# A change to a kernel

A Trainium2 kernel in raw Bass. Each change is traced through the code before it is run; then its result is given, and at the end why.

## The inputs

From the reference program:

~~~python
kernel_name = 'mk_macaron_d2_jaxref_r8_4b9b11'
~~~

The reference program's inputs, by name, type and shape:

~~~text
L0_attn_x: float32 [8, 512, 128]
L0_attn_ln1_g: float32 [128]
L0_attn_ln1_b: float32 [128]
L0_attn_ln2_g: float32 [128]
L0_attn_ln2_b: float32 [128]
L0_attn_Wq: float32 [128, 128]
L0_attn_bq: float32 [128]
L0_attn_Wk: float32 [128, 128]
L0_attn_bk: float32 [128]
L0_attn_Wv: float32 [128, 128]
L0_attn_bv: float32 [128]
L0_attn_Wi: float32 [128, 1]
L0_attn_bi: float32 [1]
L0_attn_Wf: float32 [128, 1]
L0_attn_bf: float32 [1]
L0_attn_Wo: float32 [128, 128]
L0_attn_bo: float32 [128]
L0_attn_W1: float32 [128, 384]
L0_attn_b1: float32 [384]
L0_attn_W2: float32 [384, 128]
L0_attn_b2: float32 [128]
L0_ffn_norm_w: float32 [128]
L0_ffn_w1: float32 [512, 128]
L0_ffn_w3: float32 [512, 128]
L0_ffn_w2: float32 [128, 512]
L0_ffn_gate_w: float32 [8, 128]
L0_ffn_a1: float32 [8, 16, 128]
L0_ffn_b1: float32 [8, 512, 16]
L0_ffn_a3: float32 [8, 16, 128]
L0_ffn_b3: float32 [8, 512, 16]
L0_ffn_a2: float32 [8, 16, 512]
L0_ffn_b2: float32 [8, 128, 16]
L1_attn_Wk: float32 [128, 128]
L1_attn_Wq: float32 [128, 128]
L1_attn_Wv: float32 [128, 128]
L1_attn_Wa: float32 [128, 128]
L1_attn_Wb: float32 [128, 128]
L1_ffn_centroids: float32 [8, 128]
L1_ffn_ln_g: float32 [8, 128]
L1_ffn_ln_b: float32 [8, 128]
L1_ffn_w1: float32 [8, 128, 512]
L1_ffn_b1: float32 [8, 512]
L1_ffn_w2: float32 [8, 512, 128]
L1_ffn_b2: float32 [8, 128]
~~~

## The kernel

This version passes the check below. Parts that the changes do not touch are left out, as marked.

~~~python
from contextlib import ExitStack
import numpy as np
import concourse.bass as bass
from concourse import mybir
F32 = mybir.dt.float32
F32R = mybir.dt.float32r
BF16 = mybir.dt.bfloat16
I32 = mybir.dt.int32
ALU = mybir.AluOpType
ACT = mybir.ActivationFunctionType
AX = mybir.AxisListType.X
P = 128
T = 4
S = P * T
NCH = 8
E = 8
R = 16
J = 4
JM = 3
EPS_LN, EPS_RMS, EPS_DEN = 1e-5, 1e-6, 1e-6
LORA, LEAK = 2.0, 0.01
REGION = NCH * S + P
NT = NCH * S // P + E
EXTRA = E * REGION
NROWS = EXTRA + E * P
STAGES = [("l0f", 0), ("l0a", 0), ("l0f", 1), ("l1f", 0), ("l1a", 0), ("l1f", 1)]
class Sem:
    def __init__(self, sem, per_chunk=1):
        self.sem, self.k = sem, per_chunk
# ... lines 30 to 33 left out
    def __init__(self, c, p, q, count, unit, call, stage):
        self.c, self.p, self.g, self.h = c, p, c + count * call, q + count // unit * call
        self.gs, self.stage = c + count * stage, stage
def step(s, count, unit, lanes, call, stage, body, i=None):
    def item(s):
        if i is None:
            return Item(s, s % unit, s // unit, count, unit, call, stage) if 0 <= s < count else None
        return Item(unit * i + s, s % unit, i + s // unit, count, unit, call, stage)
    body(*[item(s - n) for n in range(lanes)])
def pipeline(eng, count, unit, lanes, call, stage, body, first=0, skip=0, early=()):
    args = (count, unit, lanes, call, stage, body)
    first = max(lanes, unit, first)
    rounds = (count - first) // unit
    for s in range(skip, first):
        step(s, *args)
    with eng.Fori(0, rounds) as i:
        for s in range(first, first + unit):
            step(s, *args, i)
    for s in range(first + unit * rounds, count + lanes - 1):
        for at, run in early:
            if at == s:
                run()
        step(s, *args)
def build(nc, d, out):
    with ExitStack() as ctx:
        def sb(name, shape, dt=F32):
            return ctx.enter_context(nc.sbuf_tensor(name, shape, dt))
        def sem(name, per_chunk=1):
            return Sem(ctx.enter_context(nc.semaphore(name)), per_chunk)
        def tok(ap):
            return ap.rearrange("p (t d) -> p t d", t=T)
        bank = [ctx.enter_context(nc.psum_tensor(f"bank{i}", [P, S], F32)) for i in range(8)]
        x = sb("x", [P, NCH * T, P])
        ident = sb("ident", [P, P]); ident_bf = sb("ident_bf", [P, P], BF16)
# ... lines 68 to 80 left out
        cen = sb("cen", [P, E]); lng = sb("lng", [P, E]); lnb = sb("lnb", [P, E])
        stats = sb("stats", [P, T, 6]); part = sb("part", [P, 4, T]); mv = [sb(f"mv{i}", [P, T, 2]) for i in range(2)]
        sc = [sb(f"sc{i}", [P, 4, T]) for i in range(2)]
        yn = [sb(f"yn{i}", [P, T, P]) for i in range(2)]
        ys = [sb(f"ys{i}", [P, T, P]) for i in range(2)]
        tT = [sb(f"tT{i}", [P, S]) for i in range(2)]
        lg = sb("lg", [P, T, E]); lg2 = sb("lg2", [P, T, E]); gt = sb("gt", [P, T, E]); pr = sb("pr", [P, T, E])
# ... lines 88 to 102 left out
        z, h2, h2T = sb("z", [P, T, P]), sb("h2", [P, T, P]), gab[1][0]
        mpre, mlk, msq, moT = mT[0] + mT[1][:1], wT[0] + wT[1][:1], ua + ud[:1], oT
        stats2 = sb("stats2", [P, T, 6]); mv2 = sb("mv2", [P, T, 2]); part2 = sb("part2", [P, 4, T]); sc2 = sb("sc2", [P, 2, T])
        lower = sb("lower", [P, P]); ones = sb("ones", [P, P]); zrow = sb("zrow", [P, P])
        region = sb("region", [P, E]); one8 = sb("one8", [P, E]); tile_i = sb("tile_i", [P, NT], I32)
        tile_no = sb("tile_no", [P, NT])
        xnT = tT
        oh1 = [sb(f"oh1{i}", [P, T, E]) for i in range(2)]
        inv = [sb(f"inv{i}", [P, T]) for i in range(2)]; invs = sb("invs", [P, T]); ala = sb("ala", [P, T]); alt = sb("alt", [P, T])
        alpha = sb("alpha", [P, NCH * T])
        nxt = sb("nxt", [P, E])
        pos = sb("pos", [P, T, E]); slot = sb("slot", [P, T]); slot_i = [sb(f"slot_i{i}", [P, T], I32) for i in range(4)]
        slots = sb("slots", [P, NCH * T]); oh_all = sb("oh_all", [P, NCH * T, E]); shift = sb("shift", [P, E])
        moved = sb("moved", [P, NCH * T, E]); offs = sb("offs", [P, NCH * T]); out_rows = sb("out_rows", [P, NCH * T], I32)
        cnt = sb("cnt", [P, E]); cnt_i = sb("cnt_i", [P, E], I32); nt_i = sb("nt_i", [P, E], I32); ntf = sb("ntf", [P, E])
        ends = sb("ends", [P, E]); jump = sb("jump", [P, E]); past = sb("past", [P, NT, E]); hop = sb("hop", [P, NT, E])
        tab = sb("tab", [P, 2, NT]); tab_e = sb("tab_e", [P, NT], I32); tab_row = sb("tab_row", [P, NT], I32)
        pad_i = sb("pad_i", [P, E], I32)
        eb2b = sb("eb2b", [P, E, P])
        xin = [sb(f"xin{i}", [P, P]) for i in range(4)]
        xlT = [sb(f"xlT{i}", [P, P]) for i in range(2)]
        hb, hbT = sil, [act_[0][0], act_[0][1]]
        ob = [sb(f"ob{i}", [P, P]) for i in range(4)]
        gslot = [sb(f"gslot{i}", [P, T], I32) for i in range(2)]
        got = [sb(f"got{i}", [P, T, P]) for i in range(2)]
        yn4 = yn + got
        rows_in = nc.dram_tensor("rows_in", [NROWS, P], F32, kind="Internal").ap()
        rows_out = nc.dram_tensor("rows_out", [NT * P, P], F32, kind="Internal").ap()
        yT, zT, pr_, pT = tT, mT[0], [act_[0][0], act_[0][1]], [act_[1][0], act_[1][1]]
        vu = [z, h2]
        mxr = sb("mxr", [P, 2]); nmx = sb("nmx", [P, 2]); rs = sb("rs", [P, 2]); rsi = sb("rsi", [P, T]); tick = sb("tick", [P, 1]); held = sb("held", [P, 3])
        with nc.sbuf_tensor("split", [P, 29 * S], F32R) as split:
# ... lines 135 to 142 left out
        whole = lambda *pairs: [(t[tuple([slice(None)] * len(d[n].shape))], d[n]) for n, t in pairs]
# ... lines 144 to 150 left out
                  (eb2b[:, :, :].rearrange("p e d -> p (e d)"), d["eb2"].to_broadcast([P, E * P]))]
        late_loads = whole(("e1", e1), ("e2", e2)) + [(eb1b[:, :, :].rearrange("p e f -> p (e f)"), d["eb1"].to_broadcast([P, E * J * P]))]
        late_loaded, ffn_loaded, weights_loaded, x0_loaded, x_loaded, x_stored = sem("late_loaded"), sem("ffn_loaded"), sem("weights_loaded"), sem("x0_loaded"), sem("x_loaded"), sem("x_stored")
        zeroed, constants = sem("zeroed"), sem("constants", 8 + 2 * E)
        prod_ready, prod_saved, scaled, spread, weight_high, weight_low = (
            sem("prod_ready"), sem("prod_saved"), sem("scaled"), sem("spread"), sem("weight_high"), sem("weight_low"))
        x_done, bn_done, stats_ready = sem("x_done"), sem("bn_done", 4), sem("stats_ready")
# ... lines 158 to 178 left out
        rank_ready, rank_read, row_steps, rows_ready = (
            sem("rank_ready"), sem("rank_read"), sem("row_steps", 3), sem("rows_ready"))
        scattered = [sem(f"scattered{i}", 16 * T) for i in range(4)]
        gslot_ready, gathered = sem("gslot_ready"), [sem(f"gathered{i}", 16 * T) for i in range(2)]
        arrived = sem("arrived")
        carried_s, carried_g = sem("carried_s"), sem("carried_g")
        routing_reset, inv_steps = sem("routing_reset"), sem("inv_steps", 2)
        ends_ready, tab_steps, tabs_ready, extra_zeroed, padded = sem("ends_ready"), sem("tab_steps", 12), sem("tabs_ready"), sem("extra_zeroed", 16), sem("padded", 16 * E)
        tile_in = [sem(f"tile_in{i}", 16) for i in range(4)]
        tile_T, xlT_saved, hid_ready, hb_ready, hbT_ready, hbT_saved, o_ready, ob_ready = (
            sem(n) for n in ("tile_T", "xlT_saved", "hid_ready", "hb_ready", "hbT_ready", "hbT_saved", "o_ready", "ob_ready"))
        tile_out = [sem(f"tile_out{i}", 16) for i in range(4)]
# ... lines 191 to 196 left out
        STEPS = [(0, 0), (1, 0), (0, 1), (1, 1), (2, 0), (3, 0), (2, 1), (3, 1)]
        LAST = [STEPS.index((j, 1)) + 1 for j in range(J)]
        BH1, BH3, BV, BOUT, BMISC = (0, 1), (2, 3), (4, 5), 6, 7
        zeros8 = zrow[:, :].unsqueeze(1).to_broadcast([P, E, P])
        SPLITS = [(a1s, a1, 1.0), (a3s, a3, 1.0), (w1s, w1, 1.0), (b1s, b1, LORA), (w3s, w3, 1.0), (b3s, b3, LORA)]
        CALLS = sum(kind == "l1f" for kind, _ in STAGES)
        AFTER = {n + 1 for n, (kind, _) in enumerate(STAGES) if kind == "l1f"}
        def expert_of(eng, tile):
            return eng.value_load(tab_e[0:1, bass.ds(tile.c, 1)], min_val=0, max_val=E - 1)
        LANES = {"l0f": 4, "l0a": 6, "l1f": 3, "l1a": 4}
        UNIT = {"l0f": 2, "l0a": 2, "l1f": 4, "l1a": 2}
        def steps_early(stage):
            if stage in (-1, len(STAGES) - 1) or STAGES[stage][0] == "l1f" or STAGES[stage + 1][0] == "l1a":
# ... lines 210 to 219 left out
        def window(eng, row, first, n, most):
            return nc.values_load_multi_w_load_instructions(row[0:1, bass.ds(first, n)], engines=(eng.engine,),
                                                            min_val=0, max_val=most)[1]
# ... lines 223 to 229 left out
        def before_stage(eng, stage):
            if stage in AFTER:
                eng.wait_ge(*ob_ready(NT * (STAGES[stage - 1][1] + 1), ago=1))
            else:
                eng.wait_ge(*x_done(NCH * stage, ago=1))
        def first_chunk(ch):
            return ch.stage == 0 and isinstance(ch.c, int) and ch.c == 0
        def xc(ch):
            return x[:, bass.ds(ch.c * T, T), :]
        def fl(ap):
            return ap.rearrange("p t d -> p (t d)")
        kept_pe, kept_act, kept_dve = [], [], []
        @block.sync
        def _(sp):
            xd = d["x"].rearrange("(n p) d -> p n d", p=P)
            sp.dma_start(x[:, 0:T, :], xd[:, 0:T, :]).then_inc(x0_loaded.sem, 16)
            for dst, src in ffn_loads:
                sp.dma_start(dst, src).then_inc(ffn_loaded.sem, 16)
            sp.dma_start(x[:, T:, :], xd[:, T:, :]).then_inc(x_loaded.sem, 16)
            for dst, src in loads:
                sp.dma_start(dst, src).then_inc(weights_loaded.sem, 16)
            sp.wait_ge(*constants(0))
            sp.dma_start(rows_in[EXTRA:, :].rearrange("(n p) d -> p n d", p=P), zeros8).then_inc(extra_zeroed.sem, 16)
            l0_stages = [n for n, (kind, _) in enumerate(STAGES) if kind == "l0f"]
            if l0_stages:
                sp.wait_ge(*x_done(NCH * l0_stages[-1] + NCH - 1))
            for dst, src in late_loads:
                sp.dma_start(dst, src).then_inc(late_loaded.sem, 16)
            for call in range(CALLS):
                sp.wait_ge(*ends_ready(call))
                for r in window(sp, pad_i, 0, E, EXTRA - P):
                    sp.dma_start(rows_in[bass.ds(r, P), :], zrow[:, :]).then_inc(padded.sem, 16)
                sp.wait_ge(*tabs_ready(call))
                sp.wait_ge(*padded(call))
                for i in range(4):
                    sp.wait_ge(*scattered[i](NCH // 4 * (call + 1), ago=1))
                if call == 0:
                    sp.wait_ge(*extra_zeroed(0))
                def load(t, b, r=None):
                    if r is None:
                        r = sp.value_load(tab_row[0:1, bass.ds(t, 1)], min_val=0, max_val=NROWS - P)
                    sp.dma_start(xin[b][:, :], rows_in[bass.ds(r, P), :]).then_inc(tile_in[b].sem, 16)
                def store(t, b):
                    sp.wait_ge(*ob_ready(t + NT * call))
                    sp.dma_start(rows_out[bass.ds(t * P, P), :], ob[b][:, :]).then_inc(tile_out[b].sem, 16)
                for b in range(4):
                    load(b, b)
                def step(t, b, r=None):
                    if not isinstance(t, int) or t + 4 < NT:
                        sp.wait_ge(*tile_T(t + NT * call))
                        load(t + 4, b, r)
                    if not isinstance(t, int) or t >= 3:
                        store(t - 3, (b + 1) % 4)
                for b in range(4):
                    step(b, b)
                with sp.Fori(0, NT // 4 - 2) as i:
                    starts = window(sp, tab_row, 4 * i + 8, 4, NROWS - P)
                    for b in range(4):
                        step(4 * i + (4 + b), b, starts[b])
                for t in range(NT - 4, NT + 3):
                    step(t, t % 4)
            o = out.rearrange("a s d -> (a s) d").rearrange("(n p) d -> p n d", p=P)
            with sp.Fori(0, NCH) as c:
                sp.wait_ge(*(arrived(c + NCH * (CALLS - 1)) if STAGES[-1][0] == "l1f" else x_done(c + NCH * (len(STAGES) - 1))))
                sp.dma_start(o[:, bass.ds(c * T, T), :], x[:, bass.ds(c * T, T), :]).then_inc(x_stored.sem, 16)
            sp.wait_ge(x_stored.sem, 16 * NCH)
        @block.tensor
        def _(pe):
# ... lines 298 to 478 left out
            def expert(n0, n1, n2, n3):
                e_n1, e_n3 = experts(pe, kept_pe, n0, n3, n1, n3)
                if n1 is not None:
                    p, e = n1.p % 2, e_n1
                    pe.wait_ge(*xlT_saved(n1.g))
                    pe.wait_ge(*hb_ready(n1.g, ago=2))
                    mm(bank[p][:, :], xlT[p][:, :], e1[:, bass.ds(e, 1), :].rearrange("p a f -> p (a f)"),
                       start=True, stop=True).then_inc(hid_ready.sem, 1)
                if n0 is not None:
                    pe.wait_ge(*tile_in[n0.p](n0.h))
                    pe.wait_ge(*xlT_saved(n0.g, ago=2))
                    tr(bank[4 + n0.p % 2][:, 0:P], xin[n0.p][:, :], ident[:, :]).then_inc(tile_T.sem, 1)
                if n2 is not None:
                    p = n2.p % 2
                    pe.wait_ge(*hb_ready(n2.g))
                    pe.wait_ge(*hbT_saved(n2.g, ago=2))
                    for j in range(J):
                        last = tr(bank[2 + p][:, j * P:(j + 1) * P], hb[p][:, j * P:(j + 1) * P], ident[:, :])
                    last.then_inc(hbT_ready.sem, 1)
                if n3 is not None:
                    p, e = n3.p % 2, e_n3
                    pe.wait_ge(*hbT_saved(n3.g))
                    pe.wait_ge(*ob_ready(n3.g, ago=2))
                    for j in range(J):
                        last = mm(bank[6 + p][:, 0:P], hbT[p][:, j * P:(j + 1) * P],
                                  e2[:, bass.ds(e, 1), j, :].rearrange("p a d -> p (a d)"), start=j == 0, stop=j == J - 1)
                    last.then_inc(o_ready.sem, 1)
            def l1_attn(nx, st, pre, main):
                def rows(n):
                    if main is None:
                        return
                    g, p = main.g, main.p
                    if n < T:
                        pe.wait_ge(*exp_done(g, n - 1))
                        mm(bank[n % 2][:, :], zT[p][:, n * P:(n + 1) * P], yT[p][:, :], start=True, stop=True
                           ).then_inc(sc_ready.sem, 1)
                    if 1 <= n <= T:
                        k = (n - 1) % 2
                        pe.wait_ge(*exp_done(g, n))
                        pe.wait_ge(*pT_saved(g, n - 2))
                        transpose4(2 + k, lambda t: pr_[k][:, t * P:(t + 1) * P]).then_inc(pT_ready.sem, 1)
                    if n >= 2:
                        k = n % 2
                        pe.wait_ge(*pT_saved(g, n - 1))
                        pe.wait_ge(*ao_done(g, n - 3))
                        for t in range(T):
                            last = mm(bank[4 + k][:, 0:P], pT[k][:, t * P:(t + 1) * P], vu[p][:, t, :],
                                      start=t == 0, stop=t == T - 1)
                        last.then_inc(ao_ready.sem, 1)
# ... lines 528 to 558 left out
        def _(act):
# ... lines 560 to 664 left out
            def expert(n0, n1, n2, n3):
                e_n0, = experts(act, kept_act, n0, n3, n0)
                if n0 is not None:
                    p, e = n0.p % 2, e_n0
                    act.wait_ge(*tile_T(n0.g))
                    act.wait_ge(*hid_ready(n0.g, ago=2))
                    af(xlT[p][:, :], bank[4 + p][:, 0:P], ACT.Identity, bias=lnb[:, bass.ds(e, 1)], scale=lng[:, bass.ds(e, 1)]
                       ).then_inc(xlT_saved.sem, 1)
                if n2 is not None:
                    p = n2.p % 2
                    act.wait_ge(*hbT_ready(n2.g))
                    act.wait_ge(*o_ready(n2.g, ago=2))
                    af(hbT[p][:, :], bank[2 + p][:, :], ACT.Relu).then_inc(hbT_saved.sem, 1)
            def l1_attn(nx, st, pre, main):
                def rows(n):
                    if main is None:
                        return
                    g = main.g
                    if n < T:
                        k = n % 2
                        act.wait_ge(*nmax_done(g, n + 1))
                        act.wait_ge(*pT_ready(g, n - 1))
                        act.wait_ge(*rsum_done(g, n - 1))
                        af(pr_[k][:, :], bank[k][:, :], ACT.Exp, bias=nmx[:, k:k + 1], accum_out=rs[:, k:k + 1]
                           ).then_inc(exp_done.sem, 1)
                    if 1 <= n <= T:
                        k = (n - 1) % 2
                        act.wait_ge(*pT_ready(g, n))
                        act.wait_ge(*ao_ready(g, n - 2))
                        af(pT[k][:, :], bank[2 + k][:, :], ACT.Copy).then_inc(pT_saved.sem, 1)
                rows(0)
                if pre is not None:
                    act.wait_ge(*transposed(pre.gs))
                    act.wait_ge(*ao_ready(pre.g, ago=2))
                    af(yT[pre.p][:, :], bank[7][:, :], ACT.Copy).then_inc(yT_saved.sem, 1)
                rows(1)
                rows(2)
                rows(3)
                if pre is not None:
                    act.wait_ge(*zT_ready(pre.g))
                    af(zT[pre.p][:, :], bank[7][:, :], ACT.Copy).then_inc(zT_saved.sem, 1)
                rows(4)
                if pre is not None:
                    act.wait_ge(*v_ready(pre.g))
                    af(fl(vu[pre.p]), bank[7][:, :], ACT.Copy).then_inc(v_saved.sem, 1)
# ... lines 710 to 718 left out
        def _(dve):
# ... lines 720 to 751 left out
            def normalise(pre, row, residual, free=None):
                if pre is None:
                    return
                p, yp = pre.p % 2, (yn4 if free else yn)[pre.p]
                dve.wait_ge(*scale_steps(pre.gs))
                dve.wait_ge(*transposed(pre.gs, ago=2))
                if free:
                    dve.wait_ge(*free)
                    v.tensor_tensor(invs[:, :], sc[p][:, 2, :], sc[p][:, 3, :], ALU.mult).then_inc(inv_steps.sem, 1)
                for on, dst, r in ((residual, ys[p], 1), (True, yp, row)):
                    for t in range(T * on):
                        last = v.tensor_scalar(dst[:, t, :], xc(pre)[:, t, :], mv[p][:, t, 0:1], sc[p][:, r, t:t + 1],
                                               ALU.subtract, ALU.mult)
                last.then_inc(normed.sem, 1)
                if free:
                    dve.wait_ge(*inv_steps(pre.g, 1))
                    v.tensor_tensor(inv[p][:, :], invs[:, :], sc[p][:, 1, :], ALU.mult).then_inc(inv_steps.sem, 1)
# ... lines 769 to 787 left out
                    def link(ins, n):
                        ins.then_inc(top2_steps.sem, 1)
                        dve.wait_ge(*top2_steps(g, n))
# ... lines 791 to 850 left out
            def l0_attn(st, pre, gat, nrm, up, dn):
# ... lines 852 to 896 left out
                if dn is not None:
                    dve.wait_ge(*mback_ready(dn.g))
                    dve.wait_ge(*z_added(dn.g))
                    v.tensor_tensor(xc(dn), tok(bank[4][:, :]), xc(dn), ALU.add).then_inc(x_done.sem, 1)
                statistics(st, EPS_LN)
            def route(st, pre, srt):
                normalise(pre, 3, True, scattered[pre.p](pre.h, ago=1) if pre is not None else None)
                if srt is not None:
                    g, p = srt.g, srt.p % 2
                    def link(ins, n):
                        ins.then_inc(top1_steps.sem, 1)
                        dve.wait_ge(*top1_steps(g, n))
# ... lines 909 to 924 left out
                if srt is not None:
# ... lines 926 to 930 left out
                    v.tensor_tensor(nxt[:, :], bank[5][:, T * E:T * E + E], nxt[:, :], ALU.add).then_inc(rank_read.sem, 1)
                    v.tensor_tensor(pos[:, :, :], pos[:, :, :], oh1[p][:, :, :], ALU.mult).then_inc(row_steps.sem, 1)
                    dve.wait_ge(*row_steps(g, 2))
                    v.tensor_reduce(slot[:, :], pos[:, :, :], AX, ALU.add).then_inc(row_steps.sem, 1)
                    dve.wait_ge(*row_steps(g, 3))
                    dve.wait_ge(*scattered[srt.p](srt.h, ago=1))
                    v.tensor_copy(slot_i[srt.p][:, :], slot[:, :]).then_inc(rows_ready.sem, 1)
                    v.tensor_copy(slots[:, bass.ds(srt.c * T, T)], slot[:, :])
                    v.tensor_copy(oh_all[:, bass.ds(srt.c * T, T), :], oh1[p][:, :, :])
                    dve.wait_ge(*alpha_tanh(g))
                    v.tensor_scalar(alpha[:, bass.ds(srt.c * T, T)], alt[:, :], 0.25, 0.25, ALU.mult, ALU.add
                                    ).then_inc(alpha_ready.sem, 1)
            def tables(call):
                def link(ins, n):
                    ins.then_inc(tab_steps.sem, 1)
                    dve.wait_ge(*tab_steps(call, n))
                dve.wait_ge(*alpha_ready(NCH * call + NCH - 1))
                v.tensor_copy(pad_i[:, :], nxt[:, :]).then_inc(ends_ready.sem, 1)
                link(v.tensor_tensor(cnt[:, :], nxt[:, :], region[:, :], ALU.subtract), 1)
# ... lines 950 to 957 left out
                v.tensor_reduce(tab[:, 0, :], past[:, :, :], AX, ALU.add)
                link(v.tensor_tensor(hop[:, :, :], past[:, :, :], over_e(jump[:, :]), ALU.mult), 7)
                link(v.tensor_reduce(tab[:, 1, :], hop[:, :, :], AX, ALU.add), 8)
                link(v.tensor_tensor(shift[:, :], ends[:, :], ntf[:, :], ALU.subtract), 9)
                link(v.scalar_tensor_tensor(shift[:, :], shift[:, :], float(P), region[:, :], ALU.mult, ALU.subtract), 10)
                link(v.tensor_tensor(moved[:, :, :], oh_all[:, :, :], over_e(shift[:, :], NCH * T), ALU.mult), 11)
                link(v.tensor_reduce(offs[:, :], moved[:, :, :], AX, ALU.add), 12)
                v.tensor_tensor(out_rows[:, :], slots[:, :], offs[:, :], ALU.add)
                v.tensor_scalar(tab_e[:, :], tab[:, 0, :], float(E - 1), None, ALU.min)
                v.scalar_tensor_tensor(tab_row[:, :], tile_no[:, :], float(P), tab[:, 1, :], ALU.mult, ALU.add
                                       ).then_inc(tabs_ready.sem, 1)
            def expert(n0, n1, n2, n3):
                e_n1, e_n3 = experts(dve, kept_dve, n0, n3, n1, n3)
                if n1 is not None:
                    p, e = n1.p % 2, e_n1
                    dve.wait_ge(*hid_ready(n1.g))
                    dve.wait_ge(*hbT_ready(n1.g, ago=2))
                    v.tensor_tensor(hb[p][:, :], bank[p][:, :], eb1b[:, bass.ds(e, 1), :].rearrange("p a f -> p (a f)"), ALU.add
                                    ).then_inc(hb_ready.sem, 1)
                if n3 is not None:
                    p, e = n3.p % 2, e_n3
                    dve.wait_ge(*o_ready(n3.g))
                    dve.wait_ge(*tile_out[n3.p](n3.h, ago=1))
                    v.tensor_tensor(ob[n3.p][:, :], bank[6 + p][:, 0:P], eb2b[:, bass.ds(e, 1), :].rearrange("p a d -> p (a d)"), ALU.add
                                    ).then_inc(ob_ready.sem, 1)
            def fetch(nx):
                if nx is None:
                    return
                dve.wait_ge(*gathered[nx.p](nx.h, ago=1))
                v.tensor_copy(gslot[nx.p][:, :], out_rows[:, bass.ds(nx.c * T, T)]).then_inc(gslot_ready.sem, 1)
            def arrive(ch):
                if ch is None:
                    return
                dve.wait_ge(*gathered[ch.p](ch.h))
                for t in range(T):
                    xt = xc(ch)[:, t, :]
                    last = v.scalar_tensor_tensor(xt, got[ch.p][:, t, :], alpha[:, bass.ds(ch.c * T + t, 1)], xt,
                                                  ALU.mult, ALU.add)
                last.then_inc(arrived.sem, 1)
                dve.wait_ge(*arrived(ch.g))
            def l1_attn(nx, st, pre, main):
                def rows(n):
                    if main is None:
                        return
                    g = main.g
                    if n < T:
                        k = slice(n % 2, n % 2 + 1)
                        dve.wait_ge(*sc_ready(g, n + 1))
                        dve.wait_ge(*exp_done(g, n - 1))
                        v.tensor_reduce(mxr[:, k], bank[n % 2][:, :], AX, ALU.max).then_inc(max_done.sem, 1)
                        dve.wait_ge(*max_done(g, n + 1))
                        v.tensor_scalar(nmx[:, k], mxr[:, k], -1.0, None, ALU.mult).then_inc(nmax_done.sem, 1)
                    if 1 <= n <= T:
                        k = slice((n - 1) % 2, (n - 1) % 2 + 1)
                        dve.wait_ge(*exp_done(g, n))
                        v.reciprocal(rsi[:, n - 1:n], rs[:, k]).then_inc(rsum_done.sem, 1)
                    if n >= 2:
                        dve.wait_ge(*rsum_done(g, n - 1))
                        dve.wait_ge(*ao_ready(g, n - 1))
                        xi = xc(main)[:, n - 2, :]
                        v.scalar_tensor_tensor(xi, bank[4 + n % 2][:, 0:P], rsi[:, n - 2:n - 1], xi, ALU.mult, ALU.add
                                               ).then_inc(ao_done.sem, 1)
                rows(0)
                normalise(pre, 1, False)
                fetch(nx)
                rows(1)
                rows(2)
                rows(3)
# ... lines 1026 to 1034 left out
            for stage, (kind, call) in enumerate(STAGES):
# ... lines 1036 to 1039 left out
                if kind == "l1f":
                    tables(call)
                    dve.wait_ge(*tabs_ready(call))
                    dve.wait_ge(late_loaded.sem, 16 * len(late_loads))
                    pipeline(dve, NT, 4, 4, call, stage, expert, first=5)
            if STAGES[-1][0] == "l1f":
                def last_chunks(nx, ch):
                    fetch(nx)
                    arrive(ch)
                pipeline(dve, NCH, 2, 2, CALLS - 1, stage, last_chunks)
        @block.gpsimd
        def _(pool):
            pool.memset(ident[:, :], 0.0).then_inc(zeroed.sem, 1)
            pool.wait_ge(zeroed.sem, 1)
            pool.affine_select(out=ident[:, :], in_=ident[:, :], compare_op=ALU.not_equal, fill=1.0, base=0,
                               pattern=[[-1, P]], channel_multiplier=1).then_inc(constants.sem, 1)
            pool.memset(neghalf[:, :], -0.5).then_inc(constants.sem, 1)
            pool.wait_ge(constants.sem, 1)
            pool.tensor_copy(ident_bf[:, :], ident[:, :]).then_inc(constants.sem, 1)
            for e in range(E):
                pool.memset(pri[:, :, e:e + 1], float(E - e)).then_inc(constants.sem, 1)
            for e in range(E):
                pool.memset(region[:, e:e + 1], float(e * REGION)).then_inc(constants.sem, 1)
            pool.memset(one8[:, :], 1.0).then_inc(constants.sem, 1)
            pool.memset(zrow[:, :], 0.0).then_inc(constants.sem, 1)
            pool.memset(ones[:, :], 1.0).then_inc(constants.sem, 1)
            pool.memset(lower[:, :], 1.0).then_inc(zeroed.sem, 1)
            pool.wait_ge(zeroed.sem, 2)
            pool.affine_select(out=lower[:, :], in_=lower[:, :], compare_op=ALU.is_gt, fill=0.0, base=0,
                               pattern=[[1, P]], channel_multiplier=-1).then_inc(constants.sem, 1)
            pool.iota(tile_i[:, :], pattern=[[1, NT]], base=0, channel_multiplier=0).then_inc(zeroed.sem, 1)
            pool.wait_ge(zeroed.sem, 3)
            pool.tensor_copy(tile_no[:, :], tile_i[:, :]).then_inc(constants.sem, 1)
            pool.wait_ge(*constants(0))
            def scales(st, rows=(1, 3)):
                if st is None:
                    return
                pool.wait_ge(*stats_ready(st.gs))
                pool.wait_ge(*normed(st.gs, ago=2))
                for r in rows:
                    pool.tensor_tensor(sc[st.p % 2][:, r, :], sc[st.p % 2][:, r - 1, :], neghalf[:, :], ALU.pow
                                       ).then_inc(scale_steps.sem, 2 // len(rows))
            def l0_ffn(st, pre, main, tail):
                def total(j):
# ... lines 1084 to 1135 left out
            def carry_wait(ready, g, done, n):
                pool.wait_ge(*done(g, ago=1))
                pool.wait_ge(*ready(g))
                pool.tensor_tensor(out=held[:, n:n + 1], in0=one8[:, 0:1], in1=one8[:, 0:1], op=ALU.mult).then_inc(done.sem, 1)
            def route(st, pre, srt):
                scales(st)
                if srt is not None:
                    carry_wait(rows_ready, srt.g, carried_s, 1)
                    for t in range(T):
                        pool.indirect_dma_start(rows_in[:, :], bass.IndirectOffsetOnAxis(slot_i[srt.p][:, t:t + 1], 0),
                                                yn4[srt.p][:, t, :], None).then_inc(scattered[srt.p].sem, 16)
            def gather(nx):
                if nx is None:
                    return
                carry_wait(gslot_ready, nx.g, carried_g, 2)
                for t in range(T):
                    pool.indirect_dma_start(got[nx.p][:, t, :], None, rows_out[:, :],
                                            bass.IndirectOffsetOnAxis(gslot[nx.p][:, t:t + 1], 0)).then_inc(gathered[nx.p].sem, 16)
            def l1_attn(nx, st, pre, main):
                gather(nx)
                scales(st, rows=(1,))
            for stage, (kind, call) in enumerate(STAGES):
                run_stage(pool, stage, {"l0f": l0_ffn, "l0a": l0_attn, "l1f": route, "l1a": l1_attn})
                if kind == "l1f":
                    for b in range(4):
                        pool.wait_ge(*tile_out[b](NT // 4 * (call + 1), ago=1))
            if STAGES[-1][0] == "l1f":
                pipeline(pool, NCH, 2, 2, CALLS - 1, stage, lambda nx, ch: gather(nx))
def kernel(**inputs):
    import concourse.bacc as bacc
    from concourse.bass_utils import run_bass_kernel_spmd as run
    i = {n: np.asarray(a) for n, a in inputs.items()}
    f, a, m, t = "L0_ffn_", "L0_attn_", "L1_ffn_", "L1_attn_"
    D = P
# ... lines 1170 to 1191 left out
    d = {n: nc.dram_tensor(n + "_dram", w.shape, mybir.dt.from_np(w.dtype), kind="ExternalInput").ap() for n, w in lay.items()}
    out = nc.dram_tensor("out", i["L0_attn_x"].shape, F32, kind="ExternalOutput").ap()
# ... lines 1194 to 1197 left out
~~~

## The check

Each version is built for the chip and then run in the instruction-level simulator with its race detector on. The run must end, and the outputs must be finite and agree with the reference within bounds. A version can fail by a data race, a semaphore race, a deadlock, NaN or inf, wrong values, a read of memory that it has not written, or a refusal by the build. The simulator fills memory that was never written with NaN and refuses most reads of bytes that still belong to an earlier tile. The race detector takes semaphore waits and drains, with what follows from them, as order. Queue order serves between TensorE's matmuls and transposes, except in the row-tile case below; on another engine it does not order a compute instruction's write after an earlier compute instruction's read, whatever the distance. It also counts as data races, when nothing orders them, two engines on one PSUM bank and 32-partition quadrant, reads included; two matmuls from different row tiles of one tiling mode into one bank and quadrant; and two Pool instructions in which different Q7 cores both read or both write the same 16 partitions, the cores being counted from each operand's start partition. A wait on an engine's compute instruction covers its earlier compute instructions. Most reads of SBUF or PSUM bytes last written under another tensor's name are refused, padding included.

## Change 1, to the kernel above

~~~diff
--- before.py
+++ after.py
@@ -23,6 +23,7 @@
 NT = NCH * S // P + E
 EXTRA = E * REGION
 NROWS = EXTRA + E * P
+W = P + 1
 STAGES = [("l0f", 0), ("l0a", 0), ("l0f", 1), ("l1f", 0), ("l1a", 0), ("l1f", 1)]
 class Sem:
     def __init__(self, sem, per_chunk=1):
@@ -81,7 +82,9 @@
         cen = sb("cen", [P, E]); lng = sb("lng", [P, E]); lnb = sb("lnb", [P, E])
         stats = sb("stats", [P, T, 6]); part = sb("part", [P, 4, T]); mv = [sb(f"mv{i}", [P, T, 2]) for i in range(2)]
         sc = [sb(f"sc{i}", [P, 4, T]) for i in range(2)]
-        yn = [sb(f"yn{i}", [P, T, P]) for i in range(2)]
+        yw = [sb(f"yw{i}", [P, T, W]) for i in range(4)]
+        yn4 = [w[:, :, 0:P] for w in yw]
+        yn = yn4[:2]
         ys = [sb(f"ys{i}", [P, T, P]) for i in range(2)]
         tT = [sb(f"tT{i}", [P, S]) for i in range(2)]
         lg = sb("lg", [P, T, E]); lg2 = sb("lg2", [P, T, E]); gt = sb("gt", [P, T, E]); pr = sb("pr", [P, T, E])
@@ -103,7 +106,7 @@
         z, h2, h2T = sb("z", [P, T, P]), sb("h2", [P, T, P]), gab[1][0]
         mpre, mlk, msq, moT = mT[0] + mT[1][:1], wT[0] + wT[1][:1], ua + ud[:1], oT
         stats2 = sb("stats2", [P, T, 6]); mv2 = sb("mv2", [P, T, 2]); part2 = sb("part2", [P, 4, T]); sc2 = sb("sc2", [P, 2, T])
-        lower = sb("lower", [P, P]); ones = sb("ones", [P, P]); zrow = sb("zrow", [P, P])
+        lower = sb("lower", [P, P]); ones = sb("ones", [P, P]); zrow = sb("zrow", [P, W]); token_i = sb("token_i", [P, NCH * T + 1], I32); token = sb("token", [P, NCH * T + 1])
         region = sb("region", [P, E]); one8 = sb("one8", [P, E]); tile_i = sb("tile_i", [P, NT], I32)
         tile_no = sb("tile_no", [P, NT])
         xnT = tT
@@ -112,22 +115,19 @@
         alpha = sb("alpha", [P, NCH * T])
         nxt = sb("nxt", [P, E])
         pos = sb("pos", [P, T, E]); slot = sb("slot", [P, T]); slot_i = [sb(f"slot_i{i}", [P, T], I32) for i in range(4)]
-        slots = sb("slots", [P, NCH * T]); oh_all = sb("oh_all", [P, NCH * T, E]); shift = sb("shift", [P, E])
-        moved = sb("moved", [P, NCH * T, E]); offs = sb("offs", [P, NCH * T]); out_rows = sb("out_rows", [P, NCH * T], I32)
         cnt = sb("cnt", [P, E]); cnt_i = sb("cnt_i", [P, E], I32); nt_i = sb("nt_i", [P, E], I32); ntf = sb("ntf", [P, E])
         ends = sb("ends", [P, E]); jump = sb("jump", [P, E]); past = sb("past", [P, NT, E]); hop = sb("hop", [P, NT, E])
         tab = sb("tab", [P, 2, NT]); tab_e = sb("tab_e", [P, NT], I32); tab_row = sb("tab_row", [P, NT], I32)
         pad_i = sb("pad_i", [P, E], I32)
         eb2b = sb("eb2b", [P, E, P])
-        xin = [sb(f"xin{i}", [P, P]) for i in range(4)]
+        xin = [sb(f"xin{i}", [P, W]) for i in range(4)]
         xlT = [sb(f"xlT{i}", [P, P]) for i in range(2)]
         hb, hbT = sil, [act_[0][0], act_[0][1]]
         ob = [sb(f"ob{i}", [P, P]) for i in range(4)]
-        gslot = [sb(f"gslot{i}", [P, T], I32) for i in range(2)]
-        got = [sb(f"got{i}", [P, T, P]) for i in range(2)]
-        yn4 = yn + got
-        rows_in = nc.dram_tensor("rows_in", [NROWS, P], F32, kind="Internal").ap()
-        rows_out = nc.dram_tensor("rows_out", [NT * P, P], F32, kind="Internal").ap()
+        ids = [sb(f"ids{i}", [P, 1], I32) for i in range(4)]
+        got = [yn4[2], yn4[3]]
+        rows_in = nc.dram_tensor("rows_in", [NROWS, W], F32, kind="Internal").ap()
+        rows_out = nc.dram_tensor("rows_out", [NCH * S + P, P], F32, kind="Internal").ap()
         yT, zT, pr_, pT = tT, mT[0], [act_[0][0], act_[0][1]], [act_[1][0], act_[1][1]]
         vu = [z, h2]
         mxr = sb("mxr", [P, 2]); nmx = sb("nmx", [P, 2]); rs = sb("rs", [P, 2]); rsi = sb("rsi", [P, T]); tick = sb("tick", [P, 1]); held = sb("held", [P, 3])
@@ -151,7 +151,7 @@
                   (eb2b[:, :, :].rearrange("p e d -> p (e d)"), d["eb2"].to_broadcast([P, E * P]))]
         late_loads = whole(("e1", e1), ("e2", e2)) + [(eb1b[:, :, :].rearrange("p e f -> p (e f)"), d["eb1"].to_broadcast([P, E * J * P]))]
         late_loaded, ffn_loaded, weights_loaded, x0_loaded, x_loaded, x_stored = sem("late_loaded"), sem("ffn_loaded"), sem("weights_loaded"), sem("x0_loaded"), sem("x_loaded"), sem("x_stored")
-        zeroed, constants = sem("zeroed"), sem("constants", 8 + 2 * E)
+        zeroed, constants = sem("zeroed"), sem("constants", 10 + 2 * E)
         prod_ready, prod_saved, scaled, spread, weight_high, weight_low = (
             sem("prod_ready"), sem("prod_saved"), sem("scaled"), sem("spread"), sem("weight_high"), sem("weight_low"))
         x_done, bn_done, stats_ready = sem("x_done"), sem("bn_done", 4), sem("stats_ready")
@@ -179,11 +179,12 @@
         rank_ready, rank_read, row_steps, rows_ready = (
             sem("rank_ready"), sem("rank_read"), sem("row_steps", 3), sem("rows_ready"))
         scattered = [sem(f"scattered{i}", 16 * T) for i in range(4)]
-        gslot_ready, gathered = sem("gslot_ready"), [sem(f"gathered{i}", 16 * T) for i in range(2)]
+        fetched = [sem(f"fetched{i}", 16) for i in range(2)]
         arrived = sem("arrived")
-        carried_s, carried_g = sem("carried_s"), sem("carried_g")
+        carried_s, carried_o, ids_ready = sem("carried_s"), sem("carried_o"), sem("ids_ready")
         routing_reset, inv_steps = sem("routing_reset"), sem("inv_steps", 2)
-        ends_ready, tab_steps, tabs_ready, extra_zeroed, padded = sem("ends_ready"), sem("tab_steps", 12), sem("tabs_ready"), sem("extra_zeroed", 16), sem("padded", 16 * E)
+        numbered = sem("numbered")
+        ends_ready, tab_steps, tabs_ready, extra_zeroed, padded = sem("ends_ready"), sem("tab_steps", 8), sem("tabs_ready"), sem("extra_zeroed", 16), sem("padded", 16 * E)
         tile_in = [sem(f"tile_in{i}", 16) for i in range(4)]
         tile_T, xlT_saved, hid_ready, hb_ready, hbT_ready, hbT_saved, o_ready, ob_ready = (
             sem(n) for n in ("tile_T", "xlT_saved", "hid_ready", "hb_ready", "hbT_ready", "hbT_saved", "o_ready", "ob_ready"))
@@ -197,13 +198,13 @@
         STEPS = [(0, 0), (1, 0), (0, 1), (1, 1), (2, 0), (3, 0), (2, 1), (3, 1)]
         LAST = [STEPS.index((j, 1)) + 1 for j in range(J)]
         BH1, BH3, BV, BOUT, BMISC = (0, 1), (2, 3), (4, 5), 6, 7
-        zeros8 = zrow[:, :].unsqueeze(1).to_broadcast([P, E, P])
+        zeros8 = zrow[:, :].unsqueeze(1).to_broadcast([P, E, W])
         SPLITS = [(a1s, a1, 1.0), (a3s, a3, 1.0), (w1s, w1, 1.0), (b1s, b1, LORA), (w3s, w3, 1.0), (b3s, b3, LORA)]
         CALLS = sum(kind == "l1f" for kind, _ in STAGES)
         AFTER = {n + 1 for n, (kind, _) in enumerate(STAGES) if kind == "l1f"}
         def expert_of(eng, tile):
             return eng.value_load(tab_e[0:1, bass.ds(tile.c, 1)], min_val=0, max_val=E - 1)
-        LANES = {"l0f": 4, "l0a": 6, "l1f": 3, "l1a": 4}
+        LANES = {"l0f": 4, "l0a": 6, "l1f": 3, "l1a": 3}
         UNIT = {"l0f": 2, "l0a": 2, "l1f": 4, "l1a": 2}
         def steps_early(stage):
             if stage in (-1, len(STAGES) - 1) or STAGES[stage][0] == "l1f" or STAGES[stage + 1][0] == "l1a":
@@ -241,6 +242,7 @@
         kept_pe, kept_act, kept_dve = [], [], []
         @block.sync
         def _(sp):
+            o = out.rearrange("a s d -> (a s) d").rearrange("(n p) d -> p n d", p=P)
             xd = d["x"].rearrange("(n p) d -> p n d", p=P)
             sp.dma_start(x[:, 0:T, :], xd[:, 0:T, :]).then_inc(x0_loaded.sem, 16)
             for dst, src in ffn_loads:
@@ -269,29 +271,42 @@
                     if r is None:
                         r = sp.value_load(tab_row[0:1, bass.ds(t, 1)], min_val=0, max_val=NROWS - P)
                     sp.dma_start(xin[b][:, :], rows_in[bass.ds(r, P), :]).then_inc(tile_in[b].sem, 16)
-                def store(t, b):
-                    sp.wait_ge(*ob_ready(t + NT * call))
-                    sp.dma_start(rows_out[bass.ds(t * P, P), :], ob[b][:, :]).then_inc(tile_out[b].sem, 16)
                 for b in range(4):
                     load(b, b)
-                def step(t, b, r=None):
-                    if not isinstance(t, int) or t + 4 < NT:
-                        sp.wait_ge(*tile_T(t + NT * call))
-                        load(t + 4, b, r)
-                    if not isinstance(t, int) or t >= 3:
-                        store(t - 3, (b + 1) % 4)
+                def next_load(t, b, r=None):
+                    sp.wait_ge(*tile_T(t + NT * call))
+                    sp.wait_ge(*ids_ready(t + NT * call))
+                    load(t + 4, b, r)
                 for b in range(4):
-                    step(b, b)
+                    next_load(b, b)
                 with sp.Fori(0, NT // 4 - 2) as i:
                     starts = window(sp, tab_row, 4 * i + 8, 4, NROWS - P)
                     for b in range(4):
-                        step(4 * i + (4 + b), b, starts[b])
-                for t in range(NT - 4, NT + 3):
-                    step(t, t % 4)
-            o = out.rearrange("a s d -> (a s) d").rearrange("(n p) d -> p n d", p=P)
-            with sp.Fori(0, NCH) as c:
-                sp.wait_ge(*(arrived(c + NCH * (CALLS - 1)) if STAGES[-1][0] == "l1f" else x_done(c + NCH * (len(STAGES) - 1))))
-                sp.dma_start(o[:, bass.ds(c * T, T), :], x[:, bass.ds(c * T, T), :]).then_inc(x_stored.sem, 16)
+                        next_load(4 * i + (4 + b), b, starts[b])
+                for b in range(4):
+                    sp.wait_ge(*tile_out[b](NT // 4 * (call + 1), ago=1))
+                def fetch(c, p):
+                    sp.dma_start(got[p], rows_out[bass.ds(c * S, S), :].rearrange("(t p) d -> p t d", p=P)
+                                 ).then_inc(fetched[p].sem, 16)
+                def store(c):
+                    sp.dma_start(o[:, bass.ds(c * T, T), :], x[:, bass.ds(c * T, T), :]).then_inc(x_stored.sem, 16)
+                final = call == CALLS - 1 and STAGES[-1][0] == "l1f"
+                for p in range(2):
+                    fetch(p, p)
+                with sp.Fori(0, NCH // 2 - 1) as i:
+                    for p in range(2):
+                        sp.wait_ge(*arrived(2 * i + (p + NCH * call)))
+                        fetch(2 * i + (p + 2), p)
+                        if final:
+                            store(2 * i + p)
+                if final:
+                    for c in range(NCH - 2, NCH):
+                        sp.wait_ge(*arrived(c + NCH * call))
+                        store(c)
+            if STAGES[-1][0] != "l1f":
+                for c in range(NCH):
+                    sp.wait_ge(*x_done(c + NCH * (len(STAGES) - 1)))
+                    store(c)
             sp.wait_ge(x_stored.sem, 16 * NCH)
         @block.tensor
         def _(pe):
@@ -487,7 +502,7 @@
                 if n0 is not None:
                     pe.wait_ge(*tile_in[n0.p](n0.h))
                     pe.wait_ge(*xlT_saved(n0.g, ago=2))
-                    tr(bank[4 + n0.p % 2][:, 0:P], xin[n0.p][:, :], ident[:, :]).then_inc(tile_T.sem, 1)
+                    tr(bank[4 + n0.p % 2][:, 0:P], xin[n0.p][:, 0:P], ident[:, :]).then_inc(tile_T.sem, 1)
                 if n2 is not None:
                     p = n2.p % 2
                     pe.wait_ge(*hb_ready(n2.g))
@@ -503,7 +518,7 @@
                         last = mm(bank[6 + p][:, 0:P], hbT[p][:, j * P:(j + 1) * P],
                                   e2[:, bass.ds(e, 1), j, :].rearrange("p a d -> p (a d)"), start=j == 0, stop=j == J - 1)
                     last.then_inc(o_ready.sem, 1)
-            def l1_attn(nx, st, pre, main):
+            def l1_attn(st, pre, main):
                 def rows(n):
                     if main is None:
                         return
@@ -675,7 +690,7 @@
                     act.wait_ge(*hbT_ready(n2.g))
                     act.wait_ge(*o_ready(n2.g, ago=2))
                     af(hbT[p][:, :], bank[2 + p][:, :], ACT.Relu).then_inc(hbT_saved.sem, 1)
-            def l1_attn(nx, st, pre, main):
+            def l1_attn(st, pre, main):
                 def rows(n):
                     if main is None:
                         return
@@ -901,6 +916,8 @@
                 statistics(st, EPS_LN)
             def route(st, pre, srt):
                 normalise(pre, 3, True, scattered[pre.p](pre.h, ago=1) if pre is not None else None)
+                if pre is not None:
+                    v.tensor_copy(yw[pre.p][:, :, P:W], token[:, bass.ds(pre.c * T, T)].unsqueeze(2)).then_inc(numbered.sem, 1)
                 if srt is not None:
                     g, p = srt.g, srt.p % 2
                     def link(ins, n):
@@ -935,8 +952,6 @@
                     dve.wait_ge(*row_steps(g, 3))
                     dve.wait_ge(*scattered[srt.p](srt.h, ago=1))
                     v.tensor_copy(slot_i[srt.p][:, :], slot[:, :]).then_inc(rows_ready.sem, 1)
-                    v.tensor_copy(slots[:, bass.ds(srt.c * T, T)], slot[:, :])
-                    v.tensor_copy(oh_all[:, bass.ds(srt.c * T, T), :], oh1[p][:, :, :])
                     dve.wait_ge(*alpha_tanh(g))
                     v.tensor_scalar(alpha[:, bass.ds(srt.c * T, T)], alt[:, :], 0.25, 0.25, ALU.mult, ALU.add
                                     ).then_inc(alpha_ready.sem, 1)
@@ -958,17 +973,15 @@
                 v.tensor_reduce(tab[:, 0, :], past[:, :, :], AX, ALU.add)
                 link(v.tensor_tensor(hop[:, :, :], past[:, :, :], over_e(jump[:, :]), ALU.mult), 7)
                 link(v.tensor_reduce(tab[:, 1, :], hop[:, :, :], AX, ALU.add), 8)
-                link(v.tensor_tensor(shift[:, :], ends[:, :], ntf[:, :], ALU.subtract), 9)
-                link(v.scalar_tensor_tensor(shift[:, :], shift[:, :], float(P), region[:, :], ALU.mult, ALU.subtract), 10)
-                link(v.tensor_tensor(moved[:, :, :], oh_all[:, :, :], over_e(shift[:, :], NCH * T), ALU.mult), 11)
-                link(v.tensor_reduce(offs[:, :], moved[:, :, :], AX, ALU.add), 12)
-                v.tensor_tensor(out_rows[:, :], slots[:, :], offs[:, :], ALU.add)
                 v.tensor_scalar(tab_e[:, :], tab[:, 0, :], float(E - 1), None, ALU.min)
                 v.scalar_tensor_tensor(tab_row[:, :], tile_no[:, :], float(P), tab[:, 1, :], ALU.mult, ALU.add
                                        ).then_inc(tabs_ready.sem, 1)
             def expert(n0, n1, n2, n3):
                 e_n1, e_n3 = experts(dve, kept_dve, n0, n3, n1, n3)
                 if n1 is not None:
+                    dve.wait_ge(*tile_in[n1.p](n1.h))
+                    dve.wait_ge(*tile_out[n1.p](n1.h, ago=1))
+                    v.tensor_copy(ids[n1.p][:, :], xin[n1.p][:, P:W]).then_inc(ids_ready.sem, 1)
                     p, e = n1.p % 2, e_n1
                     dve.wait_ge(*hid_ready(n1.g))
                     dve.wait_ge(*hbT_ready(n1.g, ago=2))
@@ -980,22 +993,17 @@
                     dve.wait_ge(*tile_out[n3.p](n3.h, ago=1))
                     v.tensor_tensor(ob[n3.p][:, :], bank[6 + p][:, 0:P], eb2b[:, bass.ds(e, 1), :].rearrange("p a d -> p (a d)"), ALU.add
                                     ).then_inc(ob_ready.sem, 1)
-            def fetch(nx):
-                if nx is None:
-                    return
-                dve.wait_ge(*gathered[nx.p](nx.h, ago=1))
-                v.tensor_copy(gslot[nx.p][:, :], out_rows[:, bass.ds(nx.c * T, T)]).then_inc(gslot_ready.sem, 1)
             def arrive(ch):
                 if ch is None:
                     return
-                dve.wait_ge(*gathered[ch.p](ch.h))
+                dve.wait_ge(*fetched[ch.p](ch.h))
                 for t in range(T):
                     xt = xc(ch)[:, t, :]
                     last = v.scalar_tensor_tensor(xt, got[ch.p][:, t, :], alpha[:, bass.ds(ch.c * T + t, 1)], xt,
                                                   ALU.mult, ALU.add)
                 last.then_inc(arrived.sem, 1)
                 dve.wait_ge(*arrived(ch.g))
-            def l1_attn(nx, st, pre, main):
+            def l1_attn(st, pre, main):
                 def rows(n):
                     if main is None:
                         return
@@ -1019,7 +1027,6 @@
                                                ).then_inc(ao_done.sem, 1)
                 rows(0)
                 normalise(pre, 1, False)
-                fetch(nx)
                 rows(1)
                 rows(2)
                 rows(3)
@@ -1043,10 +1050,7 @@
                     dve.wait_ge(late_loaded.sem, 16 * len(late_loads))
                     pipeline(dve, NT, 4, 4, call, stage, expert, first=5)
             if STAGES[-1][0] == "l1f":
-                def last_chunks(nx, ch):
-                    fetch(nx)
-                    arrive(ch)
-                pipeline(dve, NCH, 2, 2, CALLS - 1, stage, last_chunks)
+                pipeline(dve, NCH, 2, 1, CALLS - 1, stage, arrive)
         @block.gpsimd
         def _(pool):
             pool.memset(ident[:, :], 0.0).then_inc(zeroed.sem, 1)
@@ -1061,7 +1065,7 @@
             for e in range(E):
                 pool.memset(region[:, e:e + 1], float(e * REGION)).then_inc(constants.sem, 1)
             pool.memset(one8[:, :], 1.0).then_inc(constants.sem, 1)
-            pool.memset(zrow[:, :], 0.0).then_inc(constants.sem, 1)
+            pool.memset(zrow[:, 0:P], 0.0).then_inc(constants.sem, 1)
             pool.memset(ones[:, :], 1.0).then_inc(constants.sem, 1)
             pool.memset(lower[:, :], 1.0).then_inc(zeroed.sem, 1)
             pool.wait_ge(zeroed.sem, 2)
@@ -1070,6 +1074,10 @@
             pool.iota(tile_i[:, :], pattern=[[1, NT]], base=0, channel_multiplier=0).then_inc(zeroed.sem, 1)
             pool.wait_ge(zeroed.sem, 3)
             pool.tensor_copy(tile_no[:, :], tile_i[:, :]).then_inc(constants.sem, 1)
+            pool.iota(token_i[:, :], pattern=[[P, NCH * T + 1]], base=0, channel_multiplier=1).then_inc(zeroed.sem, 1)
+            pool.wait_ge(zeroed.sem, 4)
+            pool.tensor_copy(token[:, :], token_i[:, :]).then_inc(constants.sem, 1)
+            pool.tensor_copy(zrow[:, P:W], token_i[:, NCH * T:NCH * T + 1]).then_inc(constants.sem, 1)
             pool.wait_ge(*constants(0))
             def scales(st, rows=(1, 3)):
                 if st is None:
@@ -1143,24 +1151,18 @@
                     carry_wait(rows_ready, srt.g, carried_s, 1)
                     for t in range(T):
                         pool.indirect_dma_start(rows_in[:, :], bass.IndirectOffsetOnAxis(slot_i[srt.p][:, t:t + 1], 0),
-                                                yn4[srt.p][:, t, :], None).then_inc(scattered[srt.p].sem, 16)
-            def gather(nx):
-                if nx is None:
-                    return
-                carry_wait(gslot_ready, nx.g, carried_g, 2)
-                for t in range(T):
-                    pool.indirect_dma_start(got[nx.p][:, t, :], None, rows_out[:, :],
-                                            bass.IndirectOffsetOnAxis(gslot[nx.p][:, t:t + 1], 0)).then_inc(gathered[nx.p].sem, 16)
-            def l1_attn(nx, st, pre, main):
-                gather(nx)
+                                                yw[srt.p][:, t, :], None).then_inc(scattered[srt.p].sem, 16)
+            def expert(n0, n1, n2, n3):
+                if n3 is not None:
+                    carry_wait(ob_ready, n3.g, carried_o, 2)
+                    pool.indirect_dma_start(rows_out[:, :], bass.IndirectOffsetOnAxis(ids[n3.p][:, 0:1], 0), ob[n3.p][:, :], None
+                                            ).then_inc(tile_out[n3.p].sem, 16)
+            def l1_attn(st, pre, main):
                 scales(st, rows=(1,))
             for stage, (kind, call) in enumerate(STAGES):
                 run_stage(pool, stage, {"l0f": l0_ffn, "l0a": l0_attn, "l1f": route, "l1a": l1_attn})
                 if kind == "l1f":
-                    for b in range(4):
-                        pool.wait_ge(*tile_out[b](NT // 4 * (call + 1), ago=1))
-            if STAGES[-1][0] == "l1f":
-                pipeline(pool, NCH, 2, 2, CALLS - 1, stage, lambda nx, ch: gather(nx))
+                    pipeline(pool, NT, 4, 4, call, stage, expert, first=5)
 def kernel(**inputs):
     import concourse.bacc as bacc
     from concourse.bass_utils import run_bass_kernel_spmd as run
~~~

### Trace

1. Hunks in order.
 - `W = P + 1` is a new width of 129.
 - `yw` is four tiles [P, T, 129]. `yn4` is their first 128 columns, and `yn` is the first two views.
 - `zrow` widens to 129. `token_i` and `token` are [P, 33].
 - The `slots`, `oh_all`, `shift`, `moved`, `offs` and `out_rows` buffers go. `xin` widens, and `ids` x4 is new. `got` becomes views of `yw[2]` and `yw[3]`. `rows_in` is [NROWS, 129] and `rows_out` is [4224, 128].
 - `constants` count is 10+2E and `tab_steps` is 8. `fetched`, `carried_o`, `ids_ready` and `numbered` are new.
 - `zeros8` widens. `LANES["l1a"]` is 3.
 - SP: stores to `rows_out` go, and plain fetches and a merged output store come.
 - PE: `xin[...][:, 0:P]`. PE, ACT and DVE `l1_attn` lose `nx`.
 - DVE: writes the id column, loses the output-row arithmetic, copies `ids`, and `arrive` waits `fetched`.
 - Pool: makes the token numbers, scatters whole `yw` rows, and scatters `ob` by `ids`. The gathers go.

2. Are the constants counted right? The increments are ident affine_select, neghalf, ident_bf, one8, zrow, ones, lower and tile_no (8), 16 from the two loops, then token and the zrow column (2). The total is 26 = 10+2*8. The `zeroed` values are ident 1, lower 2, tile_i 3, token_i 4, and `pool.wait_ge(zeroed.sem, 4)` precedes both readers. All these operands start at partition 0, so each Q7 core stays on its own partitions. SP waits `constants(0)` before it sends `zeros8`. Closed.

3. Token numbers: `pattern=[[P, 33]]`, `channel_multiplier=1` gives token_i[p, n] = 128n + p. For chunk 7, t=3 this is 3968+p. Column 32 is 4096+p and goes to `zrow[:, P:W]`. Fetch of chunk c reads `rows_out[c*S ...]` as (t p), row 512c+128t+p, which agrees. The largest id is 4223 and `rows_out` has 4224 rows, so no index is out of bounds. Float32 holds these integers exactly, and the copy to int32 keeps them.

4. Id column in `yw`: `v.tensor_copy(yw[pre.p][:, :, P:W], token...)` follows `normalise`, whose `dve.wait_ge(*free)` waits for the previous scatter from that buffer. The new scatter waits `rows_ready(srt.g)`, incremented a lane later on the same engine. A wait on that increment covers the copy, although `numbered` itself is never waited on. The fetches write columns 0:P only, and each later route pass renews column P. Shapes are [P, 4, 1] on both sides. Closed.

5. `xin` reuse: for tile t, DVE copies `xin[..][:, P:W]` after `tile_in[n1.p](n1.h)`, and PE reads columns 0:P. SP's `next_load` waits both `tile_T(t)` and `ids_ready(t)` before loading t+4. The trips are t=0..3, then 4..35 from 8 rounds, so the last load is tile 39. The next call's first loads wait `ends_ready(call)`, which is later on DVE than the last ids copy. Closed.

6. `ids` and `ob` reuse: tile 4 goes to ids[0] after `tile_out[0]` of tile 0. The scatter waits `ob_ready(g)` in `carry_wait`, and that instruction follows the ids copy of g on DVE. Could this wait for itself? At DVE step s the ids wait needs scatter s-5, whose `ob_ready` came at step s-2. No cycle. Pool's pipeline runs 5..36 in eight rounds and 37..42 after, so n3 reaches 39.

7. Removed table links: `tab[:, 1, :]` is covered by link 8. `tab_steps` has 8 increments per call, provided the left-out part is unchanged as its hunk context shows. `shift` and `moved` have no readers left in print.

8. `rows_out` between scatters and fetches: SP waits all four `tile_out[b](10*(call+1), ago=1)`, the last scatter on each semaphore, and then fetches. `got[0]` is `yw[2]`; SP has waited every `scattered` before the tiles. Fetch of chunk 2 waits `arrived(0)`, and so on to chunk 7 after `arrived(5)`. In call 1, scatters come after DVE's route, hence after all eight arrivals of call 0. Where `l1_attn` calls `arrive` is left out. The final stores are chunks 0 to 5 in the loop and 6 and 7 after it, giving 128 on `x_stored`. Closed.

9. Can two scatters write the same row of `rows_out`? Within one DMA the ids are distinct. Real tokens are unique, a partial tile's padding takes 4096, 4097, ... in order, and an extra tile takes 4096..4223. Between tiles the dump rows repeat. NT is 40. The expert tiles number at most (4096 + 8*127)/128, so 39, and at least one tile is always extra. If the last expert has 100 rows in its last tile, its 28 padding rows go to 4096..4123. The following extra tile writes 4096..4223. Several extra tiles in succession all write the full 128 rows.

10. Does anything order scatter g after scatter g-1? `carry_wait(ob_ready, n3.g, carried_o, 2)` waits the earlier carry instruction, which ran before DMA g-1 was issued, and `ob_ready(g)`. DVE gives `ob_ready(g)` at step g+3. There it has waited `tile_out` for n1-4 = g-2, and for n3-4 = g-4. So g-2 is complete, but nothing waits for g-1. For g=39 that is tile 38: semaphore `tile_out[2]` at its tenth 16 is awaited only by SP at the end. The Trainium skill (DMA: Bandwidth & Descriptors) states that DMAs on one queue or engine are not ordered in their writes, and only the completion semaphore orders them. Tiles 38 and 39 are therefore two unordered writes to `rows_out[4096...]` whenever both hold padding.

11. Could the old code already have such a pair? Its stores were `rows_out[bass.ds(t * P, P), :]`, disjoint by tile. Its scatters to `rows_in` run four at a time and beside the SP pads, but on distinct rows. Their passing fits a detector that looks at real addresses, and also one that leaves indirect writes out. The printed code does not settle which. The values do not suffer, because no fetch reads rows from 4096 on.

12. Other operands: `rows_in` loads and scatters carry 129 float32 on both sides. PE reads 128 columns. The DVE narrow copies stay in SBUF. Left-out uses of `yn` or `zrow` could meet the new stride or width; they are not visible.

13. Weighing: the handshakes, counts and bounds close. The remaining fault is the shared dump rows, written by neighbouring tile scatters with only g-2 ordered, on almost any routing. The forecast is a data race in DRAM at the first call's last tiles, with a pass possible if indirect writes are not compared by row.

Verdict before the run: it fails with a data race (chance of passing: 42 in 100).

### Result

The version failed with a data race.

~~~text
RaceCondition: Single-core race (core 0)
WRITE(rows_out) without proper synchronization with prior op WRITE(rows_out) that updates tile_out3 to 144, but this WRITE only waited on tile_out3 >= 128. Both are SDMA packets (numbered per (queue, engine) ring, over the whole run, in the order their producers registered them): prior is packet #67 on SWDGE queue 0 (qPoolDynamic) engine 15; current is packet #68 on SWDGE queue 0 (qPoolDynamic) engine 0: different SDMA engines of one queue, and nothing but a waited semaphore orders packets across engines. Remedy: wait the earlier DMA's semaphore before issuing the later one, or keep every pack [cut]
Prior Instruction I-14646 :  PL DMACopy out=[dt.float32@rows_out_set:[[128, 4224], [1, 128]]] in=[dt.float32@ob3_set:[[128, 128], [1, 128]], dt.int32@ids3_set:[[1, 128], [1, 1]], R[Pool_last_index_14644]] queue=qPoolDynamic mode=Copy oob_is_err=True cce_op=AluOpType.bypass single_packet=False ant_dge_precooked=False  update:S[tile_out3]+=16
Current Instruction I-14652 :  PL DMACopy out=[dt.float32@rows_out_set:[[128, 4224], [1, 128]]] in=[dt.float32@ob0_set:[[128, 128], [1, 128]], dt.int32@ids0_set:[[1, 128], [1, 1]], R[Pool_last_index_14650]] queue=qPoolDynamic mode=Copy oob_is_err=True cce_op=AluOpType.bypass single_packet=False ant_dge_precooked=False  update:S[tile_out0]+=16
~~~

## Trying a fix

Step 10 found it, with step 9's repeated dump rows. `tile_out3` at 144 is tile 35 of call 0; the later `tile_out0` write is tile 36, holding only 128, tile 31. The remedy text is cut. Pool's `expert` must wait for scatter g-1, across the round boundary too.

~~~diff
--- before.py
+++ after.py
@@ -1155,4 +1155,5 @@
             def expert(n0, n1, n2, n3):
                 if n3 is not None:
+                    pool.wait_ge(*(tile_out[n3.p - 1](n3.h) if n3.p else tile_out[3](n3.h, ago=1)))
                     carry_wait(ob_ready, n3.g, carried_o, 2)
                     pool.indirect_dma_start(rows_out[:, :], bass.IndirectOffsetOnAxis(ids[n3.p][:, 0:1], 0), ob[n3.p][:, :], None
~~~

Tile 36 now waits `tile_out3` >= 144, tile 37 `tile_out0` >= 160, and tile 40, the first of call 1, `tile_out3` >= 160. Every scatter to `rows_out` is therefore ordered after its predecessor and, by the chain, after all earlier ones. Each wait names a scatter already issued, so it adds no cycle, and the tile at zero waits for 0. Left-out code around `arrive` may still hide a second race; that risk is moderate. Chance of passing: 83 in 100.

The patched version passed the check.

The run confirms that waiting for the previous scatter's own semaphore ends the race and that no second fault shows; the patched version was not run on a chip. The patch cures the fault but adds more order than needed: neighbouring tiles that share no dump row also wait, and so give up the overlap of consecutive scatters to `rows_out`. No other printed place needs the same mend.

## Why change 1 failed

The rule is that one queue does not order two DMA writes to common rows on different engines, and that a wait on the earlier one's completion semaphore does; the message says so, and so does the Trainium skill (DMA: Bandwidth & Descriptors). Before the change each tile's plain store had its own rows within a call, so neighbouring tiles needed no such wait.

A chip's output would not be harmed by this pair: fetches read only rows 0 to 4095, so whichever write lands last is never read. Not run on a chip.

The trace in hindsight. The forecast was right. Steps 9 and 10 decided it. One statement in step 10 is false at the end of the pipeline: "So g-2 is complete" holds only up to g = 37. For g = 38 and 39 the DVE step g+3 has no n1, the last `ids` wait is for tile 35, and the n3 waits reach only tiles 34 and 35. Scatters 36 and 37 are then not waited for either, which widens the gap and leaves the verdict as it is. "Awaited only by SP at the end" holds within call 0; in call 1 DVE waits for that count too. Step 11's doubt is settled by the failing run: earlier tiles, from 0 and 1 on, had the same missing wait, yet the first pair reported was a late one, so the checker compares the rows that indirect writes hit. The patched version's pass bears out, in the simulator, the handshakes, counts and bounds closed in steps 2 to 8. Step 7 rested on left-out table lines, and step 8 on where `arrive` is called. Step 9 rested on `tables` for which rows an extra tile reads.

To carry over. When an indirect scatter sends padding to dump rows, list the rows of neighbouring DMAs and check that in each overlapping pair the earlier DMA is complete before the later one is issued, for example by a wait on the earlier DMA's own semaphore, even if nothing reads those rows.
